# Second LayerNorm: the normalising pass moves from VectorE to ScalarE as a scale-and-bias activation, with new statistics columns, a new semaphore and reordered pipeline parts on both engines

A Trainium2 kernel in raw Bass, reviewed for correctness before it was run.

## The reference

~~~python
import numpy as np
import jax
import jax.numpy as jnp
def _softmax(x, axis=-1):
    return jax.nn.softmax(x, axis=axis)
def _gelu(x):
    return jax.nn.gelu(x, approximate=True)
def _silu(x):
    return jax.nn.silu(x)
def _sigmoid(x):
    return jax.nn.sigmoid(x)
def _layernorm(x, axis=-1, eps=1e-05):
    m = jnp.mean(x, axis=axis, keepdims=True)
    v = jnp.var(x, axis=axis, keepdims=True)
    return (x - m) / jnp.sqrt(v + eps)
def _scatter_add(tgt, idx, src, axis=0):
    return tgt.at[idx].add(src)
def _segment_sum(src, seg, n):
    return jax.ops.segment_sum(src, seg, n)
kernel_name = 'mk_xattn_ffn_d1_seqx_r4_1a51a3'
def setup_inputs(seed: int=0):
    np.random.seed(seed)
    _w = jnp.asarray
    def _rec_inputs():
        import jax
        import jax.numpy as jnp
        _rk = jax.random.key(seed)
        x = 7.22e-05 + 1 * jax.random.normal(jax.random.fold_in(_rk, 1), (4, 512, 512), jnp.float32)
        _lenS = 512 - jax.random.randint(jax.random.fold_in(_rk, 7), (4,), 0, max(1, 512 // 4) + 1, jnp.int32)
        _lenS2 = 512 - jax.random.randint(jax.random.fold_in(_rk, 8), (4,), 0, max(1, 512 // 4) + 1, jnp.int32)
        _ctx_2048P = jax.random.normal(jax.random.fold_in(_rk, 11), (4, 16, 512), jnp.float32)
        _ctx_2048c = jax.random.dirichlet(jax.random.fold_in(_rk, 511), 0.3 * jnp.ones((16,), jnp.float32), (4, 512))
        _ctx_2048t = jnp.einsum('bsk,bkd->bsd', _ctx_2048c, _ctx_2048P)
        _ctx_2048t = _ctx_2048t * jax.lax.rsqrt(jnp.mean(jnp.square(_ctx_2048t)) + 1e-12) * 0.953939
        ctx_2048 = 4.13588e-05 + 0.999923 * (_ctx_2048t + 0.3 * jax.random.normal(jax.random.fold_in(_rk, 611), (4, 512, 512), jnp.float32))
        return (x, ctx_2048)
    x, ctx_2048 = _rec_inputs()
    def _L0_xattn_setup():
        import jax, jax.numpy as jnp
        import numpy as np
        B, S, DIM, HD = (4, 256, 512, 128)
        H = DIM // HD
        GN_EPS = 0.001
        def _decay_masks(n_heads, seq_len):
            gam = 1.0 - 2.0 ** (-5.0 - jnp.arange(n_heads, dtype=jnp.float32))
            idx = jnp.arange(seq_len, dtype=jnp.float32)
            expo = idx[None, :] - idx[:, None]
            D = jnp.where(expo[None, :, :] <= 0, gam[:, None, None] ** expo[None, :, :], 0.0)
            return D / jnp.sqrt(D.sum(axis=-1))[:, None, :]
        key = jax.random.key(seed)
        ks = jax.random.split(key, 8)
        x = jax.random.normal(ks[0], (B, S, DIM), dtype=jnp.float32)
        k = jax.random.normal(ks[1], (B, S, DIM), dtype=jnp.float32)
        v = jax.random.normal(ks[2], (B, S, DIM), dtype=jnp.float32)
        Wh = jax.random.normal(ks[3], (H, HD, HD), dtype=jnp.float32) / np.sqrt(HD)
        wg_w = jax.random.normal(ks[4], (DIM, DIM), dtype=jnp.float32) / np.sqrt(DIM)
        wo_w = jax.random.normal(ks[5], (DIM, DIM), dtype=jnp.float32) / np.sqrt(DIM)
        gn_gamma = jnp.ones((DIM,), dtype=jnp.float32)
        gn_beta = jnp.zeros((DIM,), dtype=jnp.float32)
        return {'x': x, 'k': k, 'v': v, 'Wh': Wh, 'wg_w': wg_w, 'wo_w': wo_w, 'gn_gamma': gn_gamma, 'gn_beta': gn_beta}
    _L0_xattn_all = _L0_xattn_setup()
    _L0_xattn_in = {k: v for k, v in _L0_xattn_all.items() if k in ('Wh', 'wg_w', 'wo_w', 'gn_gamma', 'gn_beta')}
    del _L0_xattn_all
    def _L0_ffn_setup():
        import jax, jax.numpy as jnp
        import numpy as np
        DIM = 512
        INTER = 352
        E = 16
        TOPK = 4
        G = 4
        TOPK_G = 2
        N_SHARED = 2
        SHARED_INTER = N_SHARED * INTER
        ROUTE_SCALE = 1.0
        def _moe_forward(x, Wg, W1, W3, W2, Ws1, Ws3, Ws2):
            B, S, D = x.shape
            xt = x.reshape(-1, D)
            T = xt.shape[0]
            scores = jax.nn.softmax(xt @ Wg.T, axis=-1)
            sg = scores.reshape(T, G, E // G)
            group_scores = sg.max(axis=-1)
            gidx = jax.lax.top_k(group_scores, TOPK_G)[1]
            gmask = jax.nn.one_hot(gidx, G, dtype=jnp.float32).sum(axis=1) > 0
            masked = jnp.where(gmask[:, :, None], sg, -jnp.inf).reshape(T, E)
            topi = jax.lax.top_k(masked, TOPK)[1]
            weights = jnp.take_along_axis(scores, topi, axis=1) * ROUTE_SCALE
            combine = jnp.zeros((T, E), xt.dtype).at[jnp.arange(T)[:, None], topi].add(weights)
            h = jax.nn.silu(jnp.einsum('td,eid->eti', xt, W1)) * jnp.einsum('td,eid->eti', xt, W3)
            expert_out = jnp.einsum('eti,edi->etd', h, W2)
            y = jnp.einsum('etd,te->td', expert_out, combine)
            z = jax.nn.silu(xt @ Ws1.T) * (xt @ Ws3.T) @ Ws2.T
            return (y + z).reshape(B, S, D)
        key = jax.random.key(seed)
        ks = jax.random.split(key, 8)
        s = 0.02
        x = jax.random.normal(ks[0], (1, 512, DIM), dtype=jnp.float32)
        Wg = jax.random.normal(ks[1], (E, DIM), dtype=jnp.float32) * s
        W1 = jax.random.normal(ks[2], (E, INTER, DIM), dtype=jnp.float32) * s
        W3 = jax.random.normal(ks[3], (E, INTER, DIM), dtype=jnp.float32) * s
        W2 = jax.random.normal(ks[4], (E, DIM, INTER), dtype=jnp.float32) * s
        Ws1 = jax.random.normal(ks[5], (SHARED_INTER, DIM), dtype=jnp.float32) * s
        Ws3 = jax.random.normal(ks[6], (SHARED_INTER, DIM), dtype=jnp.float32) * s
        Ws2 = jax.random.normal(ks[7], (DIM, SHARED_INTER), dtype=jnp.float32) * s
        return {'x': x, 'Wg': Wg, 'W1': W1, 'W3': W3, 'W2': W2, 'Ws1': Ws1, 'Ws3': Ws3, 'Ws2': Ws2}
    _L0_ffn_all = _L0_ffn_setup()
    _L0_ffn_in = {k: v for k, v in _L0_ffn_all.items() if k in ('Wg', 'W1', 'W3', 'W2', 'Ws1', 'Ws3', 'Ws2')}
    del _L0_ffn_all
    return {'x': x, 'ctx_2048': ctx_2048, 'L0_xattn_Wh': _L0_xattn_in['Wh'], 'L0_xattn_wg_w': _L0_xattn_in['wg_w'], 'L0_xattn_wo_w': _L0_xattn_in['wo_w'], 'L0_xattn_gn_gamma': _L0_xattn_in['gn_gamma'], 'L0_xattn_gn_beta': _L0_xattn_in['gn_beta'], 'L0_ffn_Wg': _L0_ffn_in['Wg'], 'L0_ffn_W1': _L0_ffn_in['W1'], 'L0_ffn_W3': _L0_ffn_in['W3'], 'L0_ffn_W2': _L0_ffn_in['W2'], 'L0_ffn_Ws1': _L0_ffn_in['Ws1'], 'L0_ffn_Ws3': _L0_ffn_in['Ws3'], 'L0_ffn_Ws2': _L0_ffn_in['Ws2']}
def reference(x, ctx_2048, L0_xattn_Wh, L0_xattn_wg_w, L0_xattn_wo_w, L0_xattn_gn_gamma, L0_xattn_gn_beta, L0_ffn_Wg, L0_ffn_W1, L0_ffn_W3, L0_ffn_W2, L0_ffn_Ws1, L0_ffn_Ws3, L0_ffn_Ws2):
    import jax
    import jax.numpy as jnp
    def _L0_xattn_ref(x, k, v, Wh, wg_w, wo_w, gn_gamma, gn_beta):
        import jax, jax.numpy as jnp
        import numpy as np
        B, S, DIM, HD = (4, 256, 512, 128)
        H = DIM // HD
        GN_EPS = 0.001
        def _decay_masks(n_heads, seq_len):
            gam = 1.0 - 2.0 ** (-5.0 - jnp.arange(n_heads, dtype=jnp.float32))
            idx = jnp.arange(seq_len, dtype=jnp.float32)
            expo = idx[None, :] - idx[:, None]
            D = jnp.where(expo[None, :, :] <= 0, gam[:, None, None] ** expo[None, :, :], 0.0)
            return D / jnp.sqrt(D.sum(axis=-1))[:, None, :]
        b, s, dim = x.shape
        h, hd, _ = Wh.shape
        xh = x.reshape(b, s, h, hd)
        kh = k.reshape(b, s, h, hd)
        vh = v.reshape(b, s, h, hd)
        Q = jnp.einsum('bshd,hde->bshe', xh, Wh)
        K = jnp.einsum('bshd,hde->bshe', kh, Wh)
        V = jnp.einsum('bshd,hde->bshe', vh, Wh)
        scores = jnp.einsum('bshe,bthe->bhst', Q, K) / jnp.sqrt(jnp.float32(hd))
        Dn = _decay_masks(h, s)
        masked = scores * Dn[None, :, :, :]
        A = jnp.maximum(jnp.abs(masked.sum(axis=0)), 1.0)
        O = jnp.einsum('hst,bthe->bshe', A, V).reshape(b, s, dim)
        mu = O.mean(axis=-1, keepdims=True)
        var = O.var(axis=-1, keepdims=True)
        Y = (O - mu) / jnp.sqrt(var + GN_EPS) * gn_gamma + gn_beta
        W = jax.nn.relu(x @ wg_w)
        return W * Y @ wo_w
    def _L0_ffn_ref(x, Wg, W1, W3, W2, Ws1, Ws3, Ws2):
        import jax, jax.numpy as jnp
        import numpy as np
        DIM = 512
        INTER = 352
        E = 16
        TOPK = 4
        G = 4
        TOPK_G = 2
        N_SHARED = 2
        SHARED_INTER = N_SHARED * INTER
        ROUTE_SCALE = 1.0
        def _moe_forward(x, Wg, W1, W3, W2, Ws1, Ws3, Ws2):
            B, S, D = x.shape
            xt = x.reshape(-1, D)
            T = xt.shape[0]
            scores = jax.nn.softmax(xt @ Wg.T, axis=-1)
            sg = scores.reshape(T, G, E // G)
            group_scores = sg.max(axis=-1)
            gidx = jax.lax.top_k(group_scores, TOPK_G)[1]
            gmask = jax.nn.one_hot(gidx, G, dtype=jnp.float32).sum(axis=1) > 0
            masked = jnp.where(gmask[:, :, None], sg, -jnp.inf).reshape(T, E)
            topi = jax.lax.top_k(masked, TOPK)[1]
            weights = jnp.take_along_axis(scores, topi, axis=1) * ROUTE_SCALE
            combine = jnp.zeros((T, E), xt.dtype).at[jnp.arange(T)[:, None], topi].add(weights)
            h = jax.nn.silu(jnp.einsum('td,eid->eti', xt, W1)) * jnp.einsum('td,eid->eti', xt, W3)
            expert_out = jnp.einsum('eti,edi->etd', h, W2)
            y = jnp.einsum('etd,te->td', expert_out, combine)
            z = jax.nn.silu(xt @ Ws1.T) * (xt @ Ws3.T) @ Ws2.T
            return (y + z).reshape(B, S, D)
        return _moe_forward(x, Wg, W1, W3, W2, Ws1, Ws3, Ws2)
    x = x + _L0_xattn_ref(_layernorm(x, axis=-1), ctx_2048, ctx_2048, L0_xattn_Wh, L0_xattn_wg_w, L0_xattn_wo_w, L0_xattn_gn_gamma, L0_xattn_gn_beta)
    x = x + _L0_ffn_ref(_layernorm(x, axis=-1), L0_ffn_Wg, L0_ffn_W1, L0_ffn_W3, L0_ffn_W2, L0_ffn_Ws1, L0_ffn_Ws3, L0_ffn_Ws2)
    return x
_drawn_inputs = setup_inputs
def setup_inputs(seed=0):
    import zlib
    import numpy as np
    out = dict(_drawn_inputs(seed))
    spreads = {'L0_xattn_gn_gamma': (1.0, 0.2), 'L0_xattn_gn_beta': (0.0, 0.1)}
    factors = {'L0_ffn_Wg': 8.0,
     'L0_ffn_W1': 8.0,
     'L0_ffn_W3': 7.864,
     'L0_ffn_W2': 7.886,
     'L0_ffn_Ws1': 8.0,
     'L0_ffn_Ws3': 8.0,
     'L0_ffn_Ws2': 8.0}
    for name, (base, spread) in spreads.items():
        noise = np.random.default_rng([zlib.crc32(name.encode()), seed]).standard_normal(out[name].shape)
        drawn = base * np.exp(spread * noise) if base else spread * noise
        out[name] = jnp.asarray(drawn.astype(out[name].dtype))
    for name, factor in factors.items():
        out[name] = (out[name] * factor).astype(out[name].dtype)
    return out
~~~

## The kernel before

This version passed the check below.

Parts that the change does not touch are left out, as marked.

~~~python
from contextlib import ExitStack
import concourse.bass as bass
from concourse import mybir
ALU = mybir.AluOpType
ACT = mybir.ActivationFunctionType
F32 = mybir.dt.float32
F32R = mybir.dt.float32r
BF16 = mybir.dt.bfloat16
I32 = mybir.dt.int32
U32 = mybir.dt.uint32
AX = mybir.AxisListType.X
P = 128
B, S, D = 4, 512, 512
H, HD = 4, 128
KT = D // P
ST = S // P
Q = 32
NQ = P // Q
TOK = B * S
NT = TOK // P
E, G, TOPG, TOPK = 16, 4, 2, 4
EG = E // G
INTER = 352
IC = 3
N_SHARED = 2
XR = 4
XG = 4
GR = 4
NL = 7
NW = E + N_SHARED
W13 = KT * 2 * INTER
WCOL = W13 + IC * D
NR = TOK * TOPK // P + E
NRP = NR + 4
NTAB = NRP + E + 1 + NL + 1
PIECE = WCOL // NT
PIECES = 8
LN_EPS, GN_EPS = 1e-5, 1e-3
OUT = -1e30
LAG, PACE = 1, 9
C_ID, C_EPS, C_REST = 0, 128, 130
C_UP, C_ONE = 130, 258
C_IOTA, C_CAP, C_LT, C_LG, C_TILE, C_KDEC = 386, 402, 418, 674, 690, 770
C_ALL = 786
HC_W, HC_WT = TOK, TOK + HD
HCOL = TOK + 2 * HD
AT_OFF = [0, 512, 896, 1152]
AT_COL = 1280
PART = 8
V_BANK = [1, 0, 2, 3]
def pipeline(eng, tiles, parts, ramp=2, ring=2, each_pass=None):
    most = max(a for a, _ in parts)
    least = min(a for a, _ in parts)
# ... lines 54 to 71 left out
    for s in range(hi, tiles - min(0, least)):
        peeled(s)
def stream(eng, phases, ring, ramp=2):
    aheads = [a for ph in phases for a, fn in ph[2]]
    most, least = max(aheads), min(aheads)
# ... lines 77 to 105 left out
def xattn_moe(nc, x, heads, wg, wo, gn, wr, wexp, tables, qdecay, out):
    outer = ExitStack()
    with outer:
        def psum(name, shape, dt):
            return outer.enter_context(nc.psum_tensor(name, shape, dt))
        def sem(name):
            return outer.enter_context(nc.semaphore(name))
        def keep(name, shape, dt):
            return outer.enter_context(nc.sbuf_tensor(name, shape, dt))
# ... lines 115 to 119 left out
        with ExitStack() as parts:
            q_hi = parts.enter_context(nc.sbuf_tensor("q_hi", [P, B, S], F32R))
            q_lo = parts.enter_context(nc.sbuf_tensor("q_lo", [P, B, S], F32R))
            parts.enter_context(nc.sbuf_tensor("raw_keep", [P, WCOL - 2 * B * S + KT * D], F32))
            v_lo = parts.enter_context(nc.sbuf_tensor("v_lo", [P, ST, B * HD], F32R))
# ... lines 125 to 128 left out
        with ExitStack() as front:
            wg_hi = front.enter_context(nc.sbuf_tensor("wg_hi", [P, KT, D], F32R))
            wg_lo = front.enter_context(nc.sbuf_tensor("wg_lo", [P, KT, D], F32R))
        with ExitStack() as early:
            def sb1(name, shape, dt):
                return early.enter_context(nc.sbuf_tensor(name, shape, dt))
# ... lines 135 to 137 left out
            with ExitStack() as parts:
                at_lo = parts.enter_context(nc.sbuf_tensor("at_lo", [P, AT_COL], F32R))
# ... lines 140 to 147 left out
        with ExitStack() as routing:
            routing.enter_context(nc.sbuf_tensor("whi_first", [P, WCOL], F32))
            def sb4(name, shape, dt):
                return routing.enter_context(nc.sbuf_tensor(name, shape, dt))
# ... lines 152 to 161 left out
        with ExitStack() as late:
            late.enter_context(nc.sbuf_tensor("heads_keep", [P, KT * D + B * S + 2 * HCOL + AT_COL + HD + H * S + B + 2 * D], F32))
            wo_hi = late.enter_context(nc.sbuf_tensor("wo_hi", [P, KT, D], F32R))
            wo_lo = late.enter_context(nc.sbuf_tensor("wo_lo", [P, KT, D], F32R))
        whi = keep("whi", [P, 2, WCOL], F32R)
        wlo = keep("wlo", [P, 2, WCOL], F32R)
        raw_all, whi_all, wlo_all = (w[:, :, :].rearrange("p a n -> p (a n)") for w in (raw, whi, wlo))
        with ExitStack() as front:
            xn_hi = front.enter_context(nc.sbuf_tensor("xn_hi", [P, 2, KT, P], F32R))
            xn_lo = front.enter_context(nc.sbuf_tensor("xn_lo", [P, 2, KT, P], F32R))
        with ExitStack() as mid:
            def sb2(name, shape, dt):
                return mid.enter_context(nc.sbuf_tensor(name, shape, dt))
            o_sb = sb2("o_sb", [P, NT, D], F32)
            xin = sb2("xin", [P, 2, D], F32)
            gin = sb2("gin", [P, 2, D], F32)
            gn_sb = sb2("gn_sb", [P, 2, D], F32)
            wr_sb = sb2("wr_sb", [P, KT, E], F32)
            zero = sb2("zero", [P, D], F32)
            st1 = sb2("st1", [P, 2, 6], F32)
            mv1 = sb2("mv1", [P, 2, 2], F32)
            sd1 = sb2("sd1", [P, 2, 2], F32)
            st3 = sb2("st3", [P, NT, H, 6], F32)
            mv3 = sb2("mv3", [P, NT, 2], F32)
            sd3 = sb2("sd3", [P, 3, NT], F32)
            with ExitStack() as parts:
                ctx_hi = parts.enter_context(nc.sbuf_tensor("ctx_hi", [P, TOK], F32R))
                ctx_lo = parts.enter_context(nc.sbuf_tensor("ctx_lo", [P, TOK], F32R))
                at_hi = parts.enter_context(nc.sbuf_tensor("at_hi", [P, AT_COL], F32R))
            xr = sb2("xr", [P, XR, D], F32)
            xT = sb2("xT", [P, 2, KT, P], F32R)
            xT_lo = sb2("xT_lo", [P, 2, KT, P], F32R)
            xT2 = sb2("xT2", [P, 2, KT, P], F32)
        def sb3(name, shape, dt):
            return keep(name, shape, dt)
        xg = sb3("xg", [P, XG, D], F32)
        xhi = sb3("xhi", [P, 2, KT * P], F32R)
        xlo = sb3("xlo", [P, 2, KT * P], F32R)
        top8 = sb3("top8", [P, NT, 8], F32)
        top8f = sb3("top8f", [P, NT, 8], F32)
        score = sb3("score", [P, NT, E], F32)
        total = sb3("total", [P, 2, NT], F32)
        hx = sb3("hx", [P, IC * P], F32)
# ... lines 205 to 225 left out
        gate_d = nc.dram_tensor("gate_d", [TOK, D], F32, kind="Internal").ap()
        xn_d = nc.dram_tensor("xn_d", [TOK, D], F32, kind="Internal").ap()
        xslot_d = nc.dram_tensor("xslot_d", [NR * P, D], F32, kind="Internal").ap()
        yslot_d = nc.dram_tensor("yslot_d", [NR * P, D], F32, kind="Internal").ap()
        h_d = nc.dram_tensor("h_d", [XG * P, IC * P], F32, kind="Internal").ap()
# ... lines 231 to 235 left out
        s1_stats, s1_aggr, s1_std, s1_rstd, s1_xn = (sem(f"s1_{n}") for n in ("stats", "aggr", "std", "rstd", "xn"))
        s1_tr = sem("s1_tr")
        s1_xT, s1_xlo, s1_xnT = sem("s1_xT"), sem("s1_xlo"), sem("s1_xnT")
        wg_high, wg_low, warm = sem("wg_high"), sem("wg_low"), sem("warm")
        s1_mm = sem("s1_mm")
        s1_gate = sem("s1_gate")
        gate_stored = [sem(f"gate_stored{p}") for p in range(2)]
        head_loaded = [sem(f"head_loaded{p}") for p in range(2)]
        g_mm, g_ready, v_mm, v_ready, q_mm, q_ready = (sem(n) for n in ("g_mm", "g_ready", "v_mm", "v_ready", "q_mm", "q_ready"))
        s_mm, s_abs, at_max, at_ready, o_mm, o_ready = (sem(n) for n in ("s_mm", "s_abs", "at_max", "at_ready", "o_mm", "o_ready"))
        v_rest, q_high, q_rest, c_high, c_rest, at_high, at_rest = (
            sem(n) for n in ("v_rest", "q_high", "q_rest", "c_high", "c_rest", "at_high", "at_rest"))
        sum_c, sum_w, sum_mm, sum_ready = (sem(n) for n in ("sum_c", "sum_w", "sum_mm", "sum_ready"))
        o_inv = sem("o_inv")
        o_stats, o_aggr, o_std, o_rstd = (sem(n) for n in ("o_stats", "o_aggr", "o_std", "o_rstd"))
        gate_loaded = [sem(f"gate_loaded{p}") for p in range(2)]
        x3_loaded = [sem(f"x3_loaded{p}") for p in range(2)]
        o_normed, o_gamma, o_beta, gated = (sem(n) for n in ("o_normed", "o_gamma", "o_beta", "gated"))
        gate_affine, o_gated = sem("gate_affine"), sem("o_gated")
        a_tr, a_xT, a_lo, a_mm = (sem(n) for n in ("a_tr", "a_xT", "a_lo", "a_mm"))
        wo_high, wo_low = sem("wo_high"), sem("wo_low")
        x1_ready, l_stats, l_aggr, l_std, l_rstd, xn_ready = (sem(n) for n in ("x1_ready", "l_stats", "l_aggr", "l_std", "l_rstd", "xn_ready"))
        b_tr, b_xT, r_mm, r_ready = (sem(n) for n in ("b_tr", "b_xT", "r_mm", "r_ready"))
        xn_stored = [sem(f"xn_stored{r}") for r in range(XR)]
        rt, rt_low, rt_exp, rt_sel, rt_mm, rt_slots, rt_done = (sem(n) for n in ("rt", "rt_low", "rt_exp", "rt_sel", "rt_mm", "rt_slots", "rt_done"))
        raw_loaded = [sem(f"raw_loaded{p}") for p in range(2)]
        first_hi, first_lo, w_hi = (sem(n) for n in ("first_hi", "first_lo", "w_hi"))
        w13_ready, w2_ready = sem("w13_ready"), sem("w2_ready")
        xg_loaded = [sem(f"xg_loaded{r}") for r in range(XG)]
        x_tr = sem("x_tr")
        x_hi, x_lo = sem("x_hi"), sem("x_lo")
        mm1 = sem("mm1")
        silu, h_ready, h_tr, h_hi, h_lo, h_pad = (sem(n) for n in ("silu", "h_ready", "h_tr", "h_hi", "h_lo", "h_pad"))
        h_stored = [sem(f"h_stored{r}") for r in range(XG)]
        h_loaded = [sem(f"h_loaded{r}") for r in range(XG)]
        mm2 = sem("mm2")
        y_out = sem("y_out")
        y_stored = [sem(f"y_stored{p}") for p in range(2)]
        scat_loaded = [sem(f"scat_loaded{r}") for r in range(XR)]
        scattered = [sem(f"scattered{r}") for r in range(XR)]
        gathered = [sem(f"gathered{r}") for r in range(GR)]
        comb = sem("comb")
        out_stored = [sem(f"out_stored{p}") for p in range(2)]
# ... lines 279 to 293 left out
        def _(sp):
# ... lines 295 to 331 left out
            def load_x3(t, r, turn):
                if type(t) is int and t < 2:
                    return
                sp.wait_ge(x1_ready, t - 1)
                sp.dma_start(xin[:, r % 2, :], rows(x, r * ST + turn)).then_inc(x3_loaded[r % 2], 16)
            def store_xn(t, r, turn):
                sp.wait_ge(xn_ready, t + 1)
                sp.dma_start(rows(xn_d, t), xr[:, r, :]).then_inc(xn_stored[r], 16)
            def load_tile(base, src):
                def fn(t, r, turn):
# ... lines 342 to 347 left out
            def first_tiles(t, p, half):
                if 8 <= t < 8 + XG:
                    sp.wait_ge(gated, XG)
                    sp.wait_ge(xn_stored[t - 8], 16)
                    load_tile(0, xn_d)(t - 8, t - 8, 0)
            pipeline(sp, NT, [(3, load_gate), (-2, store_xn), (1, load_x3), (0, first_tiles)], ramp=NT, ring=B)
            for r in range(XR):
                sp.wait_ge(xn_stored[r], 16 * (NT // XR))
            sp.wait_ge(r_ready, NT)
            def next_tile(t, r, turn):
# ... lines 358 to 363 left out
            def store_out(t, r, turn):
                sp.wait_ge(y_out, 2 + NT + NR + t + 1)
                sp.wait_ge(comb, TOPK * (t + 1))
                sp.dma_start(rows(out, r * ST + turn), x1[:, t, :]).then_inc(out_stored[r % 2], 16)
            def load_scat(t, r, turn):
                if type(t) is not int or t >= XR:
# ... lines 370 to 396 left out
        def _(pool):
# ... lines 398 to 418 left out
            def at_remainder(h, j):
                blk = slice(AT_OFF[j], AT_OFF[j] + S - P * j)
                pool.wait_ge(at_high, ST * h + j + 1)
                pool.tensor_tensor(at_lo[:, blk], at_sb[:, blk], at_hi[:, blk].bitcast(F32), ALU.subtract).then_inc(at_rest, 1)
            def ctx_remainder(h):
                for b in range(B):
# ... lines 425 to 539 left out
            for t in range(NT):
# ... lines 541 to 545 left out
                for k in range(TOPK):
                    pool.indirect_dma_start(
                        out=gath[:, t % GR, k, :], out_offset=None, in_=yslot_d,
                        in_offset=bass.IndirectOffsetOnAxis(ap=sloti[:, t * TOPK + k:t * TOPK + k + 1], axis=0)).then_inc(gathered[t % GR], 16)
        @block.scalar
        def _(act):
# ... lines 552 to 556 left out
            def wg_split(ks):
                for k in ks:
                    act.wait_ge(w1_loaded[k], 16)
                    act.activation(wg_hi[:, k, :], wg_sb[:, k, :], ACT.Copy).then_inc(wg_high, 1)
            def std_1(t, p, half):
                act.wait_ge(s1_aggr, t + 1)
                act.activation(sd1[:, p, 0:1], mv1[:, p, 1:2], ACT.Sqrt, bias=const[:, C_EPS:C_EPS + 1]).then_inc(s1_std, 1)
                if type(t) is int and t == 0:
                    wg_split((0,))
# ... lines 566 to 568 left out
            def evac_1(t, p, half):
                act.wait_ge(s1_tr, XR + t + 1)
                act.wait_ge(s1_mm, t + 1)
                act.activation(xn_hi[:, p, :, :], ps[:, p, :], ACT.Copy).then_inc(s1_xT, 1)
            def keep_1(t, p, half):
                act.wait_ge(s1_xlo, t + 1)
                act.activation(xnT[:, :, bass.ds(t * P, P)], ps[:, p, :].rearrange("p (k n) -> p k n", k=KT), ACT.Copy).then_inc(s1_xnT, 1)
            def relu_1(t, p, half):
                act.wait_ge(s1_mm, 2 + t + 1)
# ... lines 578 to 583 left out
            def ctx_high(h, batches=range(B)):
                act.wait_ge(head_loaded[h % 2], 64 + 16 * (h // 2))
                act.wait_ge(s_mm, ST * h)
                for b in batches:
                    cols = slice(b * S, (b + 1) * S)
                    act.activation(ctx_hi[:, cols], head_in[:, h % 2, cols], ACT.Copy).then_inc(c_high, 1)
            def first_ctx(t, p, half):
                if type(t) is int and NT - 3 <= t < NT:
                    ctx_high(0, ((0, 1), (2,), (3,))[t - NT + 3])
            pipeline(act, NT, [(0, evac_1_on), (2, std_1), (-1, relu_1), (0, keep_1), (0, first_ctx)])
            def queries_high(h):
                for b in range(B):
                    act.wait_ge(q_ready, B * h + b + 1)
                    act.activation(q_hi[:, b, :], q_sb[:, b, :], ACT.Copy).then_inc(q_high, 1)
            def at_rounded(h, j):
                blk = slice(AT_OFF[j], AT_OFF[j] + S - P * j)
                act.wait_ge(at_ready, ST * h + j + 1)
                act.activation(at_hi[:, blk], at_sb[:, blk], ACT.Copy).then_inc(at_high, 1)
            def values_high(h, blocks):
                for tt in blocks:
                    act.wait_ge(v_mm, ST * h + tt + 1)
                    act.activation(v_hi[:, tt, :], ps[:, V_BANK[tt], :], ACT.Copy).then_inc(v_ready, 1)
            def head(h, p, half):
                act.wait_ge(o_mm, ST * h)
                values_high(h, (0, 1) if h + 1 == H else range(ST))
                act.wait_ge(w3_loaded, 48)
                act.activation(wo_hi[:, h, :], wo_sb[:, h, :], ACT.Copy).then_inc(wo_high, 1)
                for j in range(ST):
                    act.wait_ge(s_mm, ST * h + j + 1)
                    n = S - P * j
                    act.activation(at_sb[:, AT_OFF[j]:AT_OFF[j] + n], ps[:, 4 + j % 2, 0:n], ACT.Abs,
                                   scale=const[:, bass.ds(C_KDEC + h * ST + j, 1)]).then_inc(s_abs, 1)
                    if j == 1:
                        act.wait_ge(sum_mm, h + 1)
                        act.wait_ge(o_ready, ST * h)
                        act.activation(v_sum, ps[:, 6, :], ACT.Copy).then_inc(sum_ready, 1)
                    if j == ST - 1 and h + 1 == H:
                        values_high(h, (2,))
# ... lines 622 to 631 left out
            def key_sums(h):
# ... lines 633 to 636 left out
                for b in range(B):
                    act.activation(w_sum[:, b * HD:(b + 1) * HD], head_in[:, h % 2, HC_W:HC_W + HD], ACT.Identity,
                                   scale=ctx_sum[:, b:b + 1]).then_inc(sum_w, 1)
            queries_high(0)
            key_sums(0)
            for h in range(H):
                head(h, h % 2, h // 2)
            def std_o(i):
                act.wait_ge(o_aggr, B * (i + 1))
                act.activation(sd3[:, 0, B * i:B * (i + 1)], mv3[:, B * i:B * (i + 1), 1], ACT.Sqrt,
                               bias=const[:, C_EPS + 1:C_EPS + 2]).then_inc(o_std, 1)
            def norm_o(t):
                act.wait_ge(o_rstd, t // B + 1 if type(t) is int else ST)
                act.activation(o_sb[:, bass.ds(t, 1), :], o_sb[:, bass.ds(t, 1), :], ACT.Identity,
                               bias=sd3[:, 2, bass.ds(t, 1)], scale=sd3[:, 1, bass.ds(t, 1)]).then_inc(o_normed, 1)
            def norm_ahead(t, p, half):
                if type(t) is not int or t >= B:
                    norm_o(t)
            def std_late(t, p, half):
                if type(t) is int and t == 0:
                    act.wait_ge(raw_loaded[0], 16)
                if type(t) is int and 1 <= t <= 2:
                    std_o(t + 1)
            def first_high(slot):
                def fn(t, p, half):
                    if slot and type(t) is int and t == 0:
                        act.wait_ge(raw_loaded[1], 16)
                    act.activation(whi[:, slot, bass.ds(t * PIECE, PIECE)], raw[:, slot, bass.ds(t * PIECE, PIECE)], ACT.Copy).then_inc(first_hi, 1)
                return fn
            def evac_a(t, p, half):
                act.wait_ge(a_tr, t + 1)
                if type(t) is not int or t >= 2:
                    act.wait_ge(a_mm, t - 1)
                act.activation(xT[:, p, :, :], ps[:, p, :], ACT.Copy).then_inc(a_xT, 1)
            std_o(0)
            act.sem_inc(o_normed, 1)
            norm_o(1)
            evac_a(0, 0, 0)
            std_o(1)
            norm_o(2)
            norm_o(3)
            def evac_on(t, p, half):
                if type(t) is not int or t:
                    evac_a(t, p, half)
            def evac_b(t, p, half):
                act.wait_ge(b_tr, t + 1)
                if type(t) is not int or t >= 2:
                    act.wait_ge(r_mm, t - 1)
                act.activation(xT2[:, p, :, :], ps[:, 4 + p, :], ACT.Copy).then_inc(b_xT, 1)
            def std_3(t, p, half):
                act.wait_ge(l_aggr, t + 1)
                act.activation(sd1[:, p, 0:1], mv1[:, p, 1:2], ACT.Sqrt, bias=const[:, C_EPS:C_EPS + 1]).then_inc(l_std, 1)
            def silu_g(base):
                def fn(t, p, half):
                    if base == NT and type(t) is int and t == NR - 1:
                        act.wait_ge(silu, base + t)
                        act.sem_inc(silu, 1)
                        return
                    act.wait_ge(mm1, 2 + base + t + 1)
                    act.wait_ge(h_ready, base + t)
                    act.activation(sg[:, :], ps[:, gate_bank(base, p), 0:INTER], ACT.Silu).then_inc(silu, 1)
                return fn
            def x_high(base):
                def fn(t, p, half):
                    act.wait_ge(x_tr, XG + base + t + 1)
                    act.wait_ge(mm1, base + t + 1)
                    act.activation(xhi[:, p, :], ps[:, p, :], ACT.Copy).then_inc(x_hi, 1)
                return fn
            def keep_tile(t, p):
                act.wait_ge(r_mm, t + 1)
                act.activation(logits[:, bass.ds(t, 1), :], ps[:, 6 + p:7 + p, 0:E], ACT.Copy).then_inc(r_ready, 1)
            def evac_b_on(t, p, half):
                if type(t) is not int or t < NT - 2:
                    evac_b(t, p, half)
            def keep_logits(t, p, half):
                if type(t) is not int or t < NT - 3:
                    keep_tile(t, p)
            def early(t, p, half):
                if type(t) is int and t == NT - 3:
                    x_high(0)(0, 0, 0)
            pipeline(act, NT, [(1, evac_on), (4, norm_ahead), (0, std_late), (0, std_3), (-2, evac_b_on), (0, first_high(0)), (-3, keep_logits), (0, early)])
            act.activation(sg[:, 0:1], const[:, C_EPS:C_EPS + 1], ACT.Silu).then_inc(warm, 1)
            evac_b(NT - 2, 0, NT // 2 - 1)
            keep_tile(NT - 3, 1)
            evac_b(NT - 1, 1, NT // 2 - 1)
            x_high(0)(1, 1, 0)
            keep_tile(NT - 2, 0)
            keep_tile(NT - 1, 1)
            act.wait_ge(warm, 2)
            silu_g(0)(0, 0, 0)
            def h_high(base):
                def fn(t, p, half):
                    if base == NT and type(t) is int and t == NR - 1:
                        return
                    act.wait_ge(h_tr, base + t + 1)
                    if base or type(t) is not int or t >= 2:
                        act.wait_ge(mm2, base + t - 1)
                    act.activation(hhi[p][:, :], ps[:, 4, 0:IC * P], ACT.Copy).then_inc(h_hi, 1)
                    if base == NT and type(t) is int and t == NR - 2:
                        act.wait_ge(h_hi, base + t + 1)
                        act.sem_inc(h_hi, 1)
                return fn
            def y_evac(t, p, half):
# ... lines 740 to 744 left out
                if type(t) is not int or t >= 2:
                    act.wait_ge(y_stored[p], 16 * half)
                act.activation(ysb[:, p, :], ps[:, 5 + p, :], ACT.Copy).then_inc(y_out, 1)
            def x_high_on(t, p, half):
                if type(t) is not int or t >= 2:
# ... lines 750 to 1069 left out
        def _(dve):
            def stats_1(t, r, turn):
# ... lines 1072 to 1074 left out
                hold(dve, s1_stats, t + 1)
                dve.bn_aggr(mv1[:, p, :], st1[:, p, :]).then_inc(s1_aggr, 1)
            def norm_1(t, r, turn):
                p = r % 2
                dve.wait_ge(s1_std, t + 1)
                dve.reciprocal(sd1[:, p, 1:2], sd1[:, p, 0:1]).then_inc(s1_rstd, 1)
                dve.wait_ge(s1_rstd, t + 1)
                dve.tensor_scalar(xq[:, r, :], xq[:, r, :], mv1[:, p, 0:1], sd1[:, p, 1:2], ALU.subtract, ALU.mult).then_inc(s1_xn, 1)
            def low_1(t, r, turn):
                p = r % 2
# ... lines 1085 to 1087 left out
                dve.tensor_tensor(xn_lo[:, p, :, :], ps[:, p, :].rearrange("p (k n) -> p k n", k=KT),
                                  xn_hi[:, p, :, :].bitcast(F32), ALU.subtract).then_inc(s1_xlo, 1)
            def wg_rest(k):
                dve.wait_ge(wg_high, k + 1)
                dve.tensor_tensor(wg_lo[:, k, :], wg_sb[:, k, :], wg_hi[:, k, :].bitcast(F32), ALU.subtract).then_inc(wg_low, 1)
            def norm_1_on(t, r, turn):
                if type(t) is not int or t >= 2:
# ... lines 1095 to 1115 left out
            def queries(h):
                dve.wait_ge(s_mm, ST * h)
                for b in range(B):
                    dve.wait_ge(q_mm, B * h + b + 1)
                    dve.tensor_tensor(q_sb[:, b:b + 1, :], ps[:, q_bank(h, b):q_bank(h, b) + 1, :], qdec[:, h:h + 1, :], ALU.mult).then_inc(q_ready, 1)
            def context_sum(h):
                dve.wait_ge(head_loaded[h % 2], 64 + 16 * (h // 2))
                dve.wait_ge(sum_w, B * h)
                dve.tensor_reduce(ctx_sum[:, :], head_in[:, h % 2, 0:TOK].rearrange("p (b s) -> p b s", b=B), AX, ALU.add).then_inc(sum_c, 1)
            def scores(h):
                for j in range(ST):
                    dve.wait_ge(s_abs, ST * h + j + 1)
                    blk = at_sb[:, AT_OFF[j]:AT_OFF[j] + S - P * j]
                    dve.tensor_scalar(blk, blk, 1.0, 0.0, ALU.subtract, ALU.max).then_inc(at_max, 1)
                    if j == 1 and h + 1 < H:
                        gram(h + 1)
# ... lines 1132 to 1146 left out
            def rstd_o(i):
# ... lines 1148 to 1150 left out
                dve.wait_ge(o_inv, i + 1)
                dve.scalar_tensor_tensor(sd3[:, 2, mine], mv3[:, mine, 0], -1.0, sd3[:, 1, mine], ALU.mult, ALU.mult).then_inc(o_rstd, 1)
            def gate_o(t, p, half):
                dve.wait_ge(o_beta, t + 1)
                dve.wait_ge(gate_loaded[p], 16 * (half + 1))
                dve.tensor_tensor(o_sb[:, bass.ds(t, 1), :], gin[:, p:p + 1, :], o_sb[:, bass.ds(t, 1), :], ALU.mult).then_inc(gated, 1)
            def values_rest(h, blocks=range(ST)):
                for tt in blocks:
                    dve.wait_ge(v_ready, ST * h + tt + 1)
                    dve.tensor_tensor(v_lo[:, tt, :], ps[:, V_BANK[tt], :], v_hi[:, tt, :].bitcast(F32), ALU.subtract).then_inc(v_rest, 1)
            def first_centred():
                dve.wait_ge(gate_affine, 2)
                dve.wait_ge(o_aggr, 1)
                dve.scalar_tensor_tensor(gin[:, 0, :], o_sb[:, 0, :], mv3[:, 0, 0:1], gate_gamma, ALU.subtract, ALU.mult).then_inc(o_gated, 1)
            def first_scaled():
                dve.wait_ge(o_rstd, 1)
                dve.wait_ge(o_gated, 1)
                dve.scalar_tensor_tensor(o_sb[:, 0, :], gin[:, 0, :], sd3[:, 1, 0:1], gate_beta, ALU.mult, ALU.add).then_inc(gated, 1)
            def a_low(t, r, turn):
                p, half = r % 2, 2 * turn + r // 2
                dve.wait_ge(a_xT, t + 1)
                dve.tensor_tensor(xT_lo[:, p, :, :], ps[:, p, :].rearrange("p (k n) -> p k n", k=KT), xT[:, p, :, :].bitcast(F32),
                                  ALU.subtract).then_inc(a_lo, 1)
            gram(0)
            context_sum(0)
# ... lines 1176 to 1208 left out
            a_low(1, 1, 0)
            def gate_ahead(t, r, turn):
                p, half = r % 2, 2 * turn + r // 2
                if type(t) is not int or t >= 2:
                    gate_o(t, p, half)
            def low_on(t, r, turn):
                if type(t) is not int or t >= 2:
                    a_low(t, r, turn)
            def stats_late(t, r, turn):
                if type(t) is int and t < 2:
                    statistics(last, 2 + t)
                if type(t) is int and 1 <= t <= 2:
                    rstd_o(1 + t)
            def second_low(t):
                dve.wait_ge(first_hi, NT + t + 1)
                at = slice(t * PIECE, (t + 1) * PIECE)
                dve.tensor_tensor(wlo[:, 1, at], raw[:, 1, at], whi[:, 1, at].bitcast(F32), ALU.subtract).then_inc(first_lo, 1)
            def norm_x1(t, r, turn):
                p, half = r % 2, 2 * turn + r // 2
                dve.wait_ge(a_mm, t + 1)
                dve.wait_ge(x3_loaded[p], 16 * (half + 1))
                dve.tensor_tensor(x1[:, bass.ds(t, 1), :], ps[:, 2 + p:3 + p, :], xin[:, p:p + 1, :], ALU.add).then_inc(x1_ready, 1)
                hold(dve, x1_ready, t + 1)
                dve.bn_stats(st1[:, p, :], x1[:, bass.ds(t, 1), :]).then_inc(l_stats, 1)
                hold(dve, l_stats, t + 1)
                dve.bn_aggr(mv1[:, p, :], st1[:, p, :]).then_inc(l_aggr, 1)
            def norm_x2(t, r, turn):
                p, half = r % 2, 2 * turn + r // 2
                dve.wait_ge(l_std, t + 1)
                dve.reciprocal(sd1[:, p, 1:2], sd1[:, p, 0:1]).then_inc(l_rstd, 1)
                dve.wait_ge(l_rstd, t + 1)
                if type(t) is not int or t >= 2:
                    dve.wait_ge(b_tr, t - 1)
                if type(t) is not int or t >= XR:
                    dve.wait_ge(xn_stored[r], 16 * turn)
                dve.tensor_scalar(xr[:, r:r + 1, :], x1[:, bass.ds(t, 1), :], mv1[:, p, 0:1], sd1[:, p, 1:2],
                                  ALU.subtract, ALU.mult).then_inc(xn_ready, 1)
            steps = [0]
            def step(ins):
                steps[0] += 1
                ins.then_inc(rt, 1)
                dve.wait_ge(rt, steps[0])
            def h_mult(base):
                def fn(t, p, half):
                    dve.wait_ge(silu, base + t + 1)
                    dve.wait_ge(h_tr, base + t)
                    dve.tensor_tensor(hx[:, 0:INTER], ps[:, 3, 0:INTER], sg[:, :], ALU.mult).then_inc(h_ready, 1)
                return fn
            def x_turn(base):
                def fn(t, r, turn):
                    p = r % 2
                    dve.wait_ge(xg_loaded[r], 16 * NQ * (base // XG + turn + 1))
                    if base or type(t) is not int or t >= 2:
                        dve.wait_ge(x_lo, base + t - 1)
                    dve.transpose(ps[:, p, :], xg[:, r, :].rearrange("p (c k j) -> p k c j", c=NQ, k=KT)).then_inc(x_tr, 1)
                return fn
            def x_low(base):
                def fn(t, r, turn):
                    p = r % 2
                    dve.wait_ge(x_hi, base + t + 1)
                    dve.tensor_tensor(xlo[:, p, :], ps[:, p, :], xhi[:, p, :].bitcast(F32), ALU.subtract).then_inc(x_lo, 1)
                return fn
            def h_low(base):
                def fn(t, r, turn):
# ... lines 1273 to 1275 left out
                    dve.wait_ge(h_hi, base + t + 1)
                    dve.tensor_tensor(hlo[p][:, :], ps[:, 4, 0:IC * P], hhi[p][:, :].bitcast(F32), ALU.subtract).then_inc(h_lo, 1)
                    if base == NT and type(t) is int and t == NR - 2:
                        dve.wait_ge(h_lo, base + t + 1)
# ... lines 1280 to 1282 left out
            def h_row(base):
                def fn(t, r, turn):
# ... lines 1285 to 1296 left out
                    else:
                        dve.wait_ge(h_tr, base + t - 1)
                    dve.tensor_tensor(hrow[:, r % 2, 0:INTER], ps[:, 3, 0:INTER], sg[:, :], ALU.mult).then_inc(h_ready, 1)
                return fn
            def h_turn(t, r, turn):
# ... lines 1302 to 1318 left out
            def add_shared(base):
              def fn(t, r, turn):
                p = r % 2
                dve.wait_ge(mm2, base + t + 1)
                dve.tensor_tensor(x1[:, bass.ds(t, 1), :], x1[:, bass.ds(t, 1), :], ps[:, 5 + p:6 + p, :], ALU.add).then_inc(y_out, 1)
              return fn
            mine = gsc[:, :, :, None].to_broadcast([P, NT, G, G])
# ... lines 1326 to 1382 left out
            def r_shifted():
                first = top8[:, :, 0:1]
                step(dve.tensor_tensor(score[:, :, :], logits[:, :, :], first.to_broadcast([P, NT, E]), ALU.subtract))
                dve.tensor_tensor(top8f[:, :, 0:TOPK], top8[:, :, 0:TOPK], first.to_broadcast([P, NT, TOPK]), ALU.subtract).then_inc(rt_low, 1)
            def r_weights():
                dve.wait_ge(rt_exp, 2)
# ... lines 1389 to 1459 left out
                if type(t) is not int or t >= 1:
                    h_mult(0)(t, p, half)
            def h_low_on(t, p, half):
                if type(t) is not int or t >= 1:
                    h_low(0)(t, p, half)
            def between(t, r, turn):
                s = t + 3
                if s == 11:
                    r_beaten(0)
                if s == 12:
                    r_groups(0)
                if s == 13:
                    x_turn(0)(0, 0, 0)
                if s == 14:
                    x_low(0)(0, 0, 0)
                if s == 15:
                    r_indices(0)
                if s == 16:
                    x_turn(0)(1, 1, 0)
                    r_experts(0)
                    x_low(0)(1, 1, 0)
            pipeline(dve, NT, [(2, gate_ahead), (1, low_on), (0, stats_late), (0, norm_x1), (-1, norm_x2), (-3, between)], ramp=NT, ring=XR)
            r_beaten(1)
            r_groups(1)
            dve.wait_ge(h_pad, 1)
            h_mult(0)(0, 0, 0)
            r_indices(1)
            r_experts(1)
            h_low(0)(0, 0, 0)
            x_turn(0)(2, 2, 0)
            issued = {"comb": 0, "y_out": 2 + NT}
            def add_last(t, r, turn):
                p = r % 2
                dve.wait_ge(mm2, NT + NR + t + 1)
                if issued["comb"]:
                    dve.wait_ge(comb, issued["comb"])
                if t == 0:
                    dve.wait_ge(y_out, 2 + NT + NR)
                dve.tensor_tensor(x1[:, t:t + 1, :], x1[:, t:t + 1, :], ps[:, 5 + p:6 + p, :], ALU.add).then_inc(y_out, 1)
                issued["y_out"] = 2 + NT + NR + t + 1
            def combine(quarter):
                def fn(s, r, turn):
                    begin, end = (max(0, min(TOPK * NT, ((4 * u + v) - 4 * LAG) * PACE // 8)) for u, v in ((s, quarter), (s, quarter + 1)))
                    for n in range(begin, end):
# ... lines 1504 to 1509 left out
                        dve.scalar_tensor_tensor(x1[:, t:t + 1, :], gath[:, t % GR, k:k + 1, :], top8[:, t:t + 1, k],
                                                 x1[:, t:t + 1, :], ALU.mult, ALU.add).then_inc(comb, 1)
                        issued["comb"] += 1
                return fn
# ... lines 1514 to 1546 left out
def kernel(**inputs):
# ... lines 1548 to 1577 left out
    aps = [nc.dram_tensor(n, a.shape, mybir.dt.from_np(a.dtype), kind="ExternalInput").ap() for n, a in arrays.items()]
    out = nc.dram_tensor("y_out", (B, S, D), F32, kind="ExternalOutput").ap()
# ... lines 1580 to 1583 left out
~~~

## The change

The change takes the full-width normalisation of `x1` off VectorE and gives it to ScalarE. ScalarE negates the mean, multiplies it by the reciprocal standard deviation to get a bias, and writes `xr` with one Identity activation, `x1 * rstd - mean * rstd`. VectorE keeps only the statistics and the reciprocal, and the reciprocal now runs early in its step. The ScalarE pipeline is fully unrolled, with `std_3` near the end of each step so that waiting for fresh statistics does not hold up the evacuations.

~~~diff
--- before.py
+++ after.py
@@ -179,9 +179,9 @@
             wr_sb = sb2("wr_sb", [P, KT, E], F32)
             zero = sb2("zero", [P, D], F32)
             st1 = sb2("st1", [P, 2, 6], F32)
             mv1 = sb2("mv1", [P, 2, 2], F32)
-            sd1 = sb2("sd1", [P, 2, 2], F32)
+            sd1 = sb2("sd1", [P, 2, 4], F32)
             st3 = sb2("st3", [P, NT, H, 6], F32)
             mv3 = sb2("mv3", [P, NT, 2], F32)
             sd3 = sb2("sd3", [P, 3, NT], F32)
             with ExitStack() as parts:
@@ -253,9 +253,10 @@
         o_normed, o_gamma, o_beta, gated = (sem(n) for n in ("o_normed", "o_gamma", "o_beta", "gated"))
         gate_affine, o_gated = sem("gate_affine"), sem("o_gated")
         a_tr, a_xT, a_lo, a_mm = (sem(n) for n in ("a_tr", "a_xT", "a_lo", "a_mm"))
         wo_high, wo_low = sem("wo_high"), sem("wo_low")
-        x1_ready, l_stats, l_aggr, l_std, l_rstd, xn_ready = (sem(n) for n in ("x1_ready", "l_stats", "l_aggr", "l_std", "l_rstd", "xn_ready"))
+        x1_ready, l_stats, l_aggr, l_std, l_rstd, l_minus, xn_ready = (
+            sem(n) for n in ("x1_ready", "l_stats", "l_aggr", "l_std", "l_rstd", "l_minus", "xn_ready"))
         b_tr, b_xT, r_mm, r_ready = (sem(n) for n in ("b_tr", "b_xT", "r_mm", "r_ready"))
         xn_stored = [sem(f"xn_stored{r}") for r in range(XR)]
         rt, rt_low, rt_exp, rt_sel, rt_mm, rt_slots, rt_done = (sem(n) for n in ("rt", "rt_low", "rt_exp", "rt_sel", "rt_mm", "rt_slots", "rt_done"))
         raw_loaded = [sem(f"raw_loaded{p}") for p in range(2)]
@@ -685,8 +686,18 @@
                 act.activation(xT2[:, p, :, :], ps[:, 4 + p, :], ACT.Copy).then_inc(b_xT, 1)
             def std_3(t, p, half):
                 act.wait_ge(l_aggr, t + 1)
                 act.activation(sd1[:, p, 0:1], mv1[:, p, 1:2], ACT.Sqrt, bias=const[:, C_EPS:C_EPS + 1]).then_inc(l_std, 1)
+                act.activation(sd1[:, p, 2:3], mv1[:, p, 0:1], ACT.Copy, scale=-1.0).then_inc(l_minus, 1)
+            def norm_x(t, p, half):
+                act.wait_ge(l_rstd, t + 1)
+                act.wait_ge(l_minus, 2 * t + 1)
+                act.activation(sd1[:, p, 3:4], sd1[:, p, 2:3], ACT.Identity, scale=sd1[:, p, 1:2]).then_inc(l_minus, 1)
+                if t >= XR:
+                    act.wait_ge(b_tr, t - XR + 1)
+                    act.wait_ge(xn_stored[t % XR], 16 * (t // XR))
+                act.wait_ge(l_minus, 2 * t + 2 + (t < NT - 1))
+                act.activation(xr[:, t % XR, :], x1[:, t, :], ACT.Identity, bias=sd1[:, p, 3:4], scale=sd1[:, p, 1:2]).then_inc(xn_ready, 1)
             def silu_g(base):
                 def fn(t, p, half):
                     if base == NT and type(t) is int and t == NR - 1:
                         act.wait_ge(silu, base + t)
@@ -713,9 +724,9 @@
                     keep_tile(t, p)
             def early(t, p, half):
                 if type(t) is int and t == NT - 3:
                     x_high(0)(0, 0, 0)
-            pipeline(act, NT, [(1, evac_on), (4, norm_ahead), (0, std_late), (0, std_3), (-2, evac_b_on), (0, first_high(0)), (-3, keep_logits), (0, early)])
+            pipeline(act, NT, [(1, evac_on), (4, norm_ahead), (0, std_late), (-1, norm_x), (-2, evac_b_on), (0, first_high(0)), (-3, keep_logits), (0, std_3), (0, early)], ramp=NT)
             act.activation(sg[:, 0:1], const[:, C_EPS:C_EPS + 1], ACT.Silu).then_inc(warm, 1)
             evac_b(NT - 2, 0, NT // 2 - 1)
             keep_tile(NT - 3, 1)
             evac_b(NT - 1, 1, NT // 2 - 1)
@@ -1234,16 +1245,11 @@
                 dve.bn_aggr(mv1[:, p, :], st1[:, p, :]).then_inc(l_aggr, 1)
             def norm_x2(t, r, turn):
                 p, half = r % 2, 2 * turn + r // 2
                 dve.wait_ge(l_std, t + 1)
+                if t >= 2:
+                    dve.wait_ge(xn_ready, t - 1)
                 dve.reciprocal(sd1[:, p, 1:2], sd1[:, p, 0:1]).then_inc(l_rstd, 1)
-                dve.wait_ge(l_rstd, t + 1)
-                if type(t) is not int or t >= 2:
-                    dve.wait_ge(b_tr, t - 1)
-                if type(t) is not int or t >= XR:
-                    dve.wait_ge(xn_stored[r], 16 * turn)
-                dve.tensor_scalar(xr[:, r:r + 1, :], x1[:, bass.ds(t, 1), :], mv1[:, p, 0:1], sd1[:, p, 1:2],
-                                  ALU.subtract, ALU.mult).then_inc(xn_ready, 1)
             steps = [0]
             def step(ins):
                 steps[0] += 1
                 ins.then_inc(rt, 1)
@@ -1477,9 +1483,9 @@
                 if s == 16:
                     x_turn(0)(1, 1, 0)
                     r_experts(0)
                     x_low(0)(1, 1, 0)
-            pipeline(dve, NT, [(2, gate_ahead), (1, low_on), (0, stats_late), (0, norm_x1), (-1, norm_x2), (-3, between)], ramp=NT, ring=XR)
+            pipeline(dve, NT, [(2, gate_ahead), (-1, norm_x2), (1, low_on), (0, stats_late), (0, norm_x1), (-3, between)], ramp=NT, ring=XR)
             r_beaten(1)
             r_groups(1)
             dve.wait_ge(h_pad, 1)
             h_mult(0)(0, 0, 0)
~~~

## The check

The check is the build for the chip, then a run in the instruction-level simulator with its race detector on. The run must end, and the outputs must be finite and agree with the reference within bounds. The ways it can end:

A. it passes
B. a data race: two accesses to the same memory (SBUF, PSUM or DRAM) that nothing orders, a PSUM bank conflict among them
C. a semaphore race: a wait that different increments can meet, or an increment or clear that is not ordered with a wait and can change what the wait sees
D. deadlock or hang: instructions wait on each other for ever, whether the build finds the cycle, the simulator stops, or the run times out
E. NaN or inf turns up in an output or on the way
F. wrong values: finite, but they differ from the reference by more than the check allows
G. a read of memory that was never written or still holds another tile's data, or an access out of bounds
H. the build refuses the kernel: no space, an operand or instruction that the hardware rules do not allow, or a check of the builder such as low-precision accumulation
I. the chip stops the program with an error

## The review, before the run

**`l_minus`, the new semaphore (least trusted).** Only two instructions increment it, both on ScalarE. They are the negated mean in `std_3` (`sd1[:, p, 2:3] ... then_inc(l_minus, 1)`) and the bias product in `norm_x` (`sd1[:, p, 3:4] ... then_inc(l_minus, 1)`). Its waits can therefore be met only by instructions earlier in ScalarE's own program.

The parts list reads `(-1, norm_x), (-2, evac_b_on), (0, first_high(0)), (-3, keep_logits), (0, std_3)`. Taken in list order, step s issues `norm_x(s-1)` before `std_3(s)`:

- Step 0: `std_3(0)` takes the count to 1.
- Step 1: `norm_x(0)` waits for `2 * t + 1` = 1, which is met. Its bias product takes the count to 2.
- Still in `norm_x(0)`: `act.wait_ge(l_minus, 2 * t + 2 + (t < NT - 1))` asks for 0 + 2 + 1 = 3.
- The third increment belongs to `std_3(1)`, which comes later in the same step, behind this wait.

ScalarE cannot get past that wait. In this order the bias product of `norm_x(t)` is increment 2t + 2, so the extra one is wrong for every t below 15. The expression fits the opposite order, with `std_3(t+1)` ahead of `norm_x(t)`: there the product is increment 2t + 3, and 32 for the last tile.

The body of `pipeline` is partly left out, so sorting by lead is conceivable. The lists are not sorted, however, and this change moves `std_3` and `norm_x2` within theirs, which would do little if order did not matter.

**Spread of the stall.** VectorE passes `norm_x2(0)` and `norm_x1(1)`, then waits in `norm_x2(1)` for `l_std` 2, which `std_3(1)` would give. `xn_ready` stays 0, so SP's `store_xn(0)` waits for ever, as does any TensorE work that needs `xr`. No other engine can supply the missing increment.

**`sd1` columns.**
- Column 0: `std_3(t+2)` follows `norm_x(t+1)`, which waits for `l_rstd` t + 2, so the reciprocal of tile t has read it.
- Column 1: `norm_x2(t+2)` waits for `xn_ready` t + 1, after `norm_x(t)` has read it.
- Columns 2 and 3: written and read on ScalarE only, and the reads after writes are guarded by `l_minus`.

**`mv1`.** `bn_aggr(t+2)` overwrites the mean that `std_3(t)` negates. The VectorE wait before it is `l_std` t + 2. That increment comes from an activation after the negation on ScalarE's in-order queue, so this holds if in-order completion counts. It is the only mildly doubtful ordering for a race.

**`xr` ring.** For t >= 4, `norm_x` waits for `b_tr` t - 3 and `xn_stored[t % XR]` at `16 * (t // XR)`. The `xn_stored` wait is the one VectorE had; its `b_tr` wait was for t - 1, from t = 2.

**`x1` read by ScalarE.** `l_rstd` t + 1 follows `x1_ready` and the statistics of tile t on VectorE, so the write has landed.

**Types and unrolling.** `t >= XR` and `t < NT - 1` need Python integers. `ramp=NT` should supply them, as the VectorE pipeline with `between` already relies on.

**Space and shapes.** `sd1` grows by 16 bytes per partition. `[P, D]` in and out with `[P, 1]` scale and bias match the form `norm_o` uses. `Copy` with an immediate scale looks ordinary.

**Numerics.** `x * rstd + (-mean * rstd)` in fp32 differs from subtract-then-multiply only by rounding for inputs of this scale. The Trainium skill's page "ScalarE: Activation LUTs" gives scale and bias as one fused multiply-add, which fits this use.

**Order of failure.** The stall is at the first `norm_x`, before any `sd1`, `mv1` or `xr` slot is reused in the new scheme, so a race in those reuses would not show first.

Chances: A 6%, B 2%, C 1%, D 87%, E 0%, F 1%, G 1%, H 2%, I 0%.

Forecast: D

## The result

The version deadlocked.

~~~text
DeadlockException: Deadlock detected!
simulate(): machine quiescent with 22 timeline(s) still parked — deadlock:
  core 0 I-1329: parked on SemWait { wait: SyncWait { sync_type: semaphore, id: 202, ant_name: Some("first_hi"), wait_mode: sem_ge_imm, wait_value: Some(2), wait_reg: None }, receive_overhead_ns: 35 }
  core 0 I-1331: parked on DeviceAcquire { device: Engine { engine: Pool, component: WAIT_STAGE }, role: OTHER, parts: DeviceParts { mask: 65535, mode: 0 } }
  core 0 I-214: parked on SemWait { wait: SyncWait { sync_type: semaphore, id: 184, ant_name: Some("xn_ready"), wait_mode: sem_ge_imm, wait_value: Some(1), wait_reg: None }, receive_overhead_ns: 0 }
  core 0 I-2572: parked on SemWait { wait: SyncWait { sync_type: semaphore, id: 183, ant_name: Some("l_minus"), wait_mode: sem_ge_imm, wait_value: Some(3), wait_reg: None }, receive_overhead_ns: 8 }
  core 0 I-2573: parked on DeviceAcquire { device: Engine { engine: Activation, component: WAIT_STAGE }, role: OTHER, parts: DeviceParts { mask: 65535, mode: 0 } }
  core 0 I-2575: parked on DeviceAcquire { device: Engine { engine: Activation, component: WAIT_STAGE }, role: OTHER, parts: DeviceParts { mask: 65535, mode: 0 } }
  core 0 I-2576: parked on DeviceAcquire { device: Engine { engine: Activation, component: WAIT_STAGE }, role: OTHER, parts: DeviceParts { mask: 65535, mode: 0 } }
  core 0 I-2578: parked on DeviceAcquire { device: Engine { engine: Activation, component: WAIT_STAGE }, role: OTHER, parts: DeviceParts { mask: 65535, mode: 0 } }
  core 0 I-4227: parked on DeviceAcquire { device: Engine { engine: PE, component: WAIT_STAGE }, role: OTHER, parts: DeviceParts { mask: 65535, mode: 0 } }
  core 0 I-4227: parked on SemWait { wait: SyncWait { sync_type: semaphore, id: 184, ant_name: Some("xn_ready"), wait_mode: sem_ge_imm, wait_value: Some(1), wait_reg: None }, receive_overhead_ns: 29 }
  core 0 I-4228: parked on DeviceAcquire { device: Engine { engine: PE, component: WAIT_STAGE }, role: OTHER, parts: DeviceParts { mask: 65535, mode: 0 } }
  core 0 I-4229: parked on DeviceAcquire { device: Engine { engine: PE, component: WAIT_STAGE }, role: OTHER, parts: DeviceParts { mask: 65535, mode: 0 } }
  core 0 I-4230: parked on DeviceAcquire { device: Engine { engine: PE, component: WAIT_STAGE }, role: OTHER, parts: DeviceParts { mask: 65535, mode: 0 } }
  core 0 I-4232: parked on DeviceAcquire { device: Engine { engine: PE, component: WAIT_STAGE }, role: OTHER, parts: DeviceParts { mask: 65535, mode: 0 } }
[cut]
~~~

## The repair

A later version passed the same check. Against the failing version:

~~~diff
--- before.py
+++ after.py
@@ -689,19 +689,19 @@
                 act.activation(sd1[:, p, 0:1], mv1[:, p, 1:2], ACT.Sqrt, bias=const[:, C_EPS:C_EPS + 1]).then_inc(l_std, 1)
                 act.activation(sd1[:, p, 2:3], mv1[:, p, 0:1], ACT.Copy, scale=-1.0).then_inc(l_minus, 1)
             def norm_x(t, p, half):
                 act.wait_ge(l_rstd, t + 1)
                 act.wait_ge(l_minus, 2 * t + 1)
                 act.activation(sd1[:, p, 3:4], sd1[:, p, 2:3], ACT.Identity, scale=sd1[:, p, 1:2]).then_inc(l_minus, 1)
                 if t >= XR:
                     act.wait_ge(b_tr, t - XR + 1)
                     act.wait_ge(xn_stored[t % XR], 16 * (t // XR))
-                act.wait_ge(l_minus, 2 * t + 2 + (t < NT - 1))
+                act.wait_ge(l_minus, 2 * t + 2)
                 act.activation(xr[:, t % XR, :], x1[:, t, :], ACT.Identity, bias=sd1[:, p, 3:4], scale=sd1[:, p, 1:2]).then_inc(xn_ready, 1)
             def silu_g(base):
                 def fn(t, p, half):
                     if base == NT and type(t) is int and t == NR - 1:
                         act.wait_ge(silu, base + t)
                         act.sem_inc(silu, 1)
                         return
                     act.wait_ge(mm1, 2 + base + t + 1)
                     act.wait_ge(h_ready, base + t)
~~~

## Why

**The fault.** It is one wait in `norm_x`: `act.wait_ge(l_minus, 2 * t + 2 + (t < NT - 1))`. It does not fit the order of parts in ScalarE's pipeline: `(-1, norm_x), (-2, evac_b_on), (0, first_high(0)), (-3, keep_logits), (0, std_3), (0, early)`.

Two lines increment `l_minus`, and both run on ScalarE. One is the negated mean in `std_3`, the other the bias product in `norm_x`. A wait for `l_minus` on ScalarE can therefore be met only by increments that stand earlier in ScalarE's own stream.

**The count, in list order:**

- Step 0: `std_3(0)` raises `l_minus` to 1.
- Step 1, `norm_x(0)`: the wait for `2 * t + 1` = 1 passes, and the bias product raises the count to 2.
- Step 1, still `norm_x(0)`: the second wait on `l_minus` asks for 0 + 2 + 1 = 3.
- Step 1, later in the list: `std_3(1)` would give increment 3.

The waiter is the second `l_minus` wait of `norm_x(0)`. The holder is `std_3(1)`, which comes after it in the same engine's program. ScalarE waits for an increment that it can issue only once the wait is over.

**The message.** It shows an instruction parked on `l_minus` with `wait_value: Some(3)`. The first `l_minus` wait of `norm_x(1)` would also ask for 3, but `xn_ready` separates the two. Waits for `xn_ready` 1 are still parked, so `norm_x(0)` has not written its tile, and the parked wait is its second one on `l_minus`.

The parked wait for `first_hi` 2 agrees. `first_high(0)` for tile 1 stands behind `norm_x(0)` in step 1, so that count stops short of 2. The TensorE instruction parked on `xn_ready` and the instructions queued behind these waits are consequences.

**The repair.** The only changed line is the wait, now `act.wait_ge(l_minus, 2 * t + 2)`. When `norm_x(t)` has issued its product, `std_3` has run for tiles 0 to t (t + 1 increments) and the product for tiles 0 to t (t + 1 increments). The total is 2t + 2.

This is a cure. The wait still guards the read of `sd1[:, p, 3:4]` against its write, because in this order the product itself is the increment that completes the count. The last tile asked for 32 before and after, since the extra term was 0 there. For the other 15 tiles it asked for one too many.

The extra 1 would fit a list in which `std_3(t + 1)` is issued before `norm_x(t)`. The product would then be increment 2t + 3 for every tile but the last. No run with `std_3` moved ahead instead of the changed wait is shown.

The rest of the change stayed as it was in the passing version: the wider `sd1`, the waits on `b_tr` and `xn_stored`, the `xn_ready` wait in `norm_x2`, the moved `norm_x2` and `ramp=NT`. None of these causes the stall.

**Not settled.** The body of `pipeline` is left out, so the list order is read from the lists and from how well it fits the parked values. The message is cut, so the wait at which VectorE stopped is not visible.

## On a chip

It would hang on a chip too, because the increment that the wait needs lies behind the wait in the same engine's instruction stream. This rests on the code and on the Trainium skill's "Debugging Trainium Hangs", which counts semaphore waits that cannot be satisfied among the usual causes of a hang; no chip run is shown.

## The review in hindsight

The review was right in letter, line and trip. The deciding step was to write out ScalarE's parts in list order with counts: "`act.wait_ge(l_minus, 2 * t + 2 + (t < NT - 1))` asks for 0 + 2 + 1 = 3", with the third increment in `std_3(1)` behind it. Noting first that both incrementers run on ScalarE closed off rescue by another engine, and the message shows that value.

One detail was stated more firmly than it had been checked: "VectorE passes `norm_x2(0)` and `norm_x1(1)`, then waits in `norm_x2(1)` for `l_std` 2". `gate_ahead` stands before `norm_x2` in VectorE's list and waits on `o_beta`. The review did not count that wait, and the cut message does not show where VectorE stopped. The verdict does not depend on it.

## What to carry to other kernels

When parts of a software pipeline change place, recount every wait whose value includes increments from a part that moved, with real numbers for the first trips and the last. If all increments of a semaphore come from the engine that waits on it, each wait value must be reachable from the instructions before it in that engine's stream; an excess of one is a certain deadlock. A term such as `+ (t < NT - 1)` states that another part runs one tile ahead, so check that claim against the order of the list.
